# A change to a kernel

A Trainium2 kernel in raw Bass. Each change is traced through the code before it is run; then its result is given, and at the end why.

## The inputs

From the reference program:

~~~python
kernel_name = 'mk_conv_attn_hybrid_d4_conv_nchw512_r4_bdd4ac'
~~~

The reference program's inputs, by name, type and shape:

~~~text
x: float32 [2, 128, 16, 16]
L0_conv_wq: float32 [16, 128]
L0_conv_bq: float32 [16]
L0_conv_wk: float32 [16, 128]
L0_conv_bk: float32 [16]
L0_conv_wv: float32 [128, 128]
L0_conv_bv: float32 [128]
L0_conv_gamma_pos: float32 [1]
L0_conv_gamma_chan: float32 [1]
L0_conv_alpha: float32 [1]
L0_conv_beta: float32 [1]
L1_conv_weight: float32 [128, 128, 3, 3]
L1_conv_bias: float32 [128]
L1_conv_mask_weight: float32 [128]
L1_conv_filter: float32 [128, 1]
L2_attn_W_Q: float32 [128, 128]
L2_attn_b_Q: float32 [128]
L2_attn_W_K: float32 [128, 128]
L2_attn_b_K: float32 [128]
L2_attn_W_V: float32 [128, 128]
L2_attn_b_V: float32 [128]
L2_attn_W_O: float32 [128, 128]
L2_attn_b_O: float32 [128]
L2_ffn_Wr: float32 [8, 128]
L2_ffn_br: float32 [8]
L2_ffn_W1: float32 [8, 128, 256]
L2_ffn_b1: float32 [8, 256]
L2_ffn_W2: float32 [8, 256, 128]
L2_ffn_b2: float32 [8, 128]
L3_attn_l_in_w: float32 [384, 128]
L3_attn_l_in_b: float32 [384]
L3_attn_l_out_w: float32 [128, 128]
L3_attn_l_out_b: float32 [128]
L3_attn_g_in_w: float32 [384, 128]
L3_attn_g_in_b: float32 [384]
L3_attn_g_out_w: float32 [128, 128]
L3_attn_g_out_b: float32 [128]
L3_attn_ffn_w1: float32 [512, 128]
L3_attn_ffn_b1: float32 [512]
L3_attn_ffn_w2: float32 [128, 512]
L3_attn_ffn_b2: float32 [128]
L3_attn_ln1_g: float32 [128]
L3_attn_ln1_b: float32 [128]
L3_attn_ln2_g: float32 [128]
L3_attn_ln2_b: float32 [128]
L3_ffn_gate_w: float32 [128, 16]
L3_ffn_routing_bias: float32 [16]
L3_ffn_w1: float32 [16, 128, 1365]
L3_ffn_w2: float32 [16, 128, 1365]
L3_ffn_w3: float32 [16, 1365, 128]
L3_ffn_sw1: float32 [128, 1365]
L3_ffn_sw2: float32 [128, 1365]
L3_ffn_sw3: float32 [1365, 128]
~~~

## The kernel

This version passes the check below. Parts that the changes do not touch are left out, as marked.

~~~python
from contextlib import ExitStack
import concourse.bass as bass
from concourse import mybir
F32 = mybir.dt.float32
BF16 = mybir.dt.bfloat16
F32R = mybir.dt.float32r
ALU = mybir.AluOpType
ACT = mybir.ActivationFunctionType
AX = mybir.AxisListType
C = 128
B = 2
SIDE = 16
PIX = SIDE * SIDE
N = B * PIX
NT = N // 128
# ... lines 16 to 21 left out
E3, K3, H3 = 16, 4, 1365
HT = -(-H3 // 128)
H_LAST = H3 - (HT - 1) * 128
H_PAD = HT * 128
SLOTS = 128
HALF = SLOTS // 2
BLOCKS = -(-N // HALF)
STREAMS = {(0, 0): (0, 7, 8, 15), (1, 0): (14, 9, 6, 1), (0, 1): (13, 10, 5, 2), (1, 1): (3, 4, 11, 12)}
RUN = E3 // len(STREAMS)
MIN_PAIRS = 7
MAX_PAIRS = 20
NI = MAX_PAIRS + 2
STEPS3 = 2 * NI
ROW_ID, ROW_WEIGHT, ROW_EXPERT, ROW_W = C, C + 1, C + 1 + K3, C + 1 + 2 * K3
GROUPS = [(0, 4), (4, 8), (8, HT)]
# ... lines 37 to 46 left out
L3_COLS = [("g_in", 3 * C), ("l_in", 3 * C), ("g_out", 2 * C), ("l_out", 2 * C), ("ffn1", FF), ("ffn2", FT * C),
           ("g_bq", 2), ("l_bq", 2), ("g_bk", 1), ("l_bk", 1), ("ffn_b1", FT), ("gate", E3)]
ROWS = [("bv", C), ("bV", C), ("bO", C), ("br", E2), ("g_bv", C), ("l_bv", C), ("g_out_b", C), ("l_out_b", C), ("ffn_b2", C), ("ln1_g", C), ("ln1_b", C),
        ("ln2_g", C), ("ln2_b", C), ("routing_bias", E3)]
# ... lines 51 to 91 left out
BESIDE = {"denominators": {3: 0, UNITS_B + 1: 1}, "spread": {4: 0, UNITS_B + 3: 1}, "project": {UNITS_B + 4: 0}}
BESIDE_BANK = {("denominators", 0): 4, ("spread", 0): 4, ("denominators", 1): 5, ("spread", 1): 5, ("denominators", 2): 4,
             ("spread", 2): 0}
# ... lines 95 to 109 left out
def build(nc, x_in, conv_w, taps_w, att_w, experts2_w, b2_w, l3_w, rows_w, sw1_in, sw2_in, sw3_in, w1_in, w2_in, w3_in, sorted_rows, out):
    with ExitStack() as ctx:
        sems = {}
        def sem(name):
            if name not in sems:
                sems[name] = ctx.enter_context(nc.semaphore(name))
            return sems[name]
        def sb(name, shape, dt=F32):
            return ctx.enter_context(nc.sbuf_tensor(name, shape, dt))
# ... lines 119 to 121 left out
        late_room = sb("late_room", [128, LATE])
# ... lines 123 to 138 left out
        bank = [ctx.enter_context(nc.psum_tensor(f"bank{i}", [128, 512], F32)) for i in range(8)]
# ... lines 140 to 154 left out
        def row(name, mid=None):
            a, n = ROW_AT[name]
            r = rows[:, a:a + n]
            return r if mid is None else r.unsqueeze(1).broadcast_to([128, mid, n])
# ... lines 159 to 162 left out
        ones = sb("ones", [128, 128])
# ... lines 164 to 169 left out
        order = sb("order", [128, E3, E3])
        minus_expert = sb("minus_expert", [128, E3])
        before2 = sb("before2", [128, E2, E2])
        stream_at = sb("stream_at", [128, len(STREAMS), RUN])
        blank = sb("blank", [128, ROW_W])
        earlier_bf = sb("earlier_bf", [128, 128], BF16)
        ones_bf = sb("ones_bf", [128, 128], BF16)
        slot_no = sb("slot_no", [128, (BLOCKS + 1) * HALF])
        x0 = room("layers01", [128, B, PIX])
        q0 = room("layers01", [C8, N])
        k0 = room("layers01", [C8, N])
# ... lines 181 to 215 left out
        token_rows = sb("token_rows", [128, NT, ROW_W])
        y = [None if k == LN_END3 else token_rows[:, :, 0:C] if k == LN_FFN3 else sb(f"y{k}", [128, NT, C])
             for k in range(6)]
        yT = [None if k == LN_END3 else sb(f"yT{k}", [128, N]) for k in range(6)]
# ... lines 220 to 224 left out
        nothing = sb("nothing", [1, 1])
# ... lines 226 to 241 left out
        eqT = room("layer2", [128, N])
        rd2 = sb("rd2", [128, NT * HEADS])
        rden2 = room("layer2", [128, NT, HEADS, HD])
        num2 = room("layer2", [128, N])
        heads2 = room("layer2", [128, N])
# ... lines 247 to 254 left out
        comb2T = sb("comb2T", [E2, N])
        ew2 = [room("experts2", [128, EXPERT2_N]) for p in range(STEPS2)]
        h2 = late("early", [128, 4, N])
        q3 = [[room("keys", [128, N]) for half in range(2)] for s in "gl"]
        k3 = [room("keys", [128, N]) for s in "gl"]
# ... lines 260 to 269 left out
        hf3 = room("keys", [128, FT, N])
        lg3 = sb("lg3", [128, NT, E3])
        m3 = sb("m3", [128, NT])
        NS = len(STREAMS)
        e3 = sb("e3", [128, NT, K3])
        s3 = sb("s3", [128, NT])
        lgm3 = sb("lgm3", [128, NT, K3])
        best = sb("best", [128, NT, 8])
        best_at = sb("best_at", [128, NT, 8], mybir.dt.uint32)
        best_no = token_rows[:, :, ROW_EXPERT:ROW_EXPERT + K3]
        same = room("mixture", [128, NT, K3, E3])
# ... lines 281 to 286 stand in the diff
        chosen_no = sb("chosen_no", [128, NT * K3])
        row_base = sb("row_base", [128, NT * K3])
        row_no = sb("row_no", [128, NT * K3], mybir.dt.int32)
        halves = sb("halves", [128, E3])
        keys3 = sb("keys3", [128, E3])
        keys_left = sb("keys_left", [128, E3])
        ranked = sb("ranked", [128, E3])
        placed = room("mixture", [128, E3, E3])
# ... lines 295 to 304 left out
        plan_int = sb("plan_int", [1, 2, 2, NI, 2], mybir.dt.int32)
# ... lines 306 to 309 left out
        w3 = [[sb(f"w3_0{x}", [128, HT, C]) for x in range(2)], [late("late", [128, HT, C]) for x in range(2)]]
        silu = room("mixture", [128, 2, 512])
        hs = room("mixture", [128, 3, N])
        he = room("mixture", [128, 2, HT, SLOTS])
        xe = room("mixture", [128, 2, SLOTS])
        outT = room("mixture", [128, B, PIX])
        slot_rows = sb("slot_rows", [128, 2, ROW_W])
        spread = sb("spread", [128, 2, N], F32R)
# ... lines 318 to 320 left out
        slot_weights = sb("slot_weights", [128, K3])
# ... lines 322 to 324 left out
        def _(sp):
# ... lines 326 to 334 left out
            sp.dma_start(sorted_rows.rearrange("k p w -> p k w"), blank[:].unsqueeze(1).broadcast_to([128, STEPS3, ROW_W]))\
# ... lines 336 to 343 left out
            def load_down(p, x, a3):
                full = (HT - 1) * 128
                sp.dma_start(w3[p][x][:, 0:HT - 1, :], a3[0:full, :].rearrange("(t p) d -> p t d", p=128))\
                    .then_inc(sem(f"down_in{p}{x}"), 16)
                sp.dma_start(w3[p][x][0:H_LAST, HT - 1, :], a3[full:H3, :]).then_inc(sem(f"down_in{p}{x}"), 16)
            load_up(0, 0, sw1_in, sw2_in)
            load_down(0, 0, sw3_in)
            def up_weights(e):
                return (w1_in[bass.ds(e, 1), :, :].rearrange("e c h -> c (e h)"),
                        w2_in[bass.ds(e, 1), :, :].rearrange("e c h -> c (e h)"))
            def down_weights(e):
                return w3_in[bass.ds(e, 1), :, :].rearrange("e h d -> (e h) d")
            def expert(k, x):
                return sp.value_load(plan_int[0:1, 0, x, :, :].rearrange("a i l -> a (i l)")[:, bass.ds(k, 1)],
                                     min_val=0, max_val=E3 - 1)
            def is_other(k, x):
                return sp.value_load(plan_int[0:1, 1, x, :, :].rearrange("a i l -> a (i l)")[:, bass.ds(k, 1)],
                                     min_val=0, max_val=1)
            sp.wait_ge(sem("plan_ready"), 1)
# ... lines 363 to 370 left out
            sp.wait_ge(sem("sb_mm"), HT)
# ... lines 372 to 374 left out
            def load_rows(p, k):
                sp.wait_ge(sem("spread_ready"), k)
                sp.dma_start(slot_rows[:, p, :], sorted_rows[bass.ds(k, 1), :, :].rearrange("k p w -> (k p) w"))\
                    .then_inc(sem(f"rows_in{p}"), 16)
            def load_step(p, k):
# ... lines 380 to 383 left out
                for x in range(2):
                    with sp.If(other[x] > 0):
                        load_up(p, x, *up_weights(e[x]))
                    with sp.If(other[x] < 1):
                        sp.sem_inc(sem(f"up_in{p}{x}"), 32)
                sp.wait_ge(sem("down_mm"), k + 1)
                sp.sem_inc(sem("down_seen"), 1)
                for x in range(2):
                    with sp.If(other[x] > 0):
# ... lines 393 to 398 stand in the diff
                load_step(1, 2 * i)
                load_step(0, 2 * i + 1)
            single = sp.value_load(pairs_int[0:1, 1:2], min_val=0, max_val=1)
            with sp.If(single > 0):
                load_step(1, 2 * n_pairs)
            with sp.If(single < 1):
# ... lines 405 to 409 left out
        def _(pool):
            def select(out, pattern, base, mult, op, fill):
                return nc.gpsimd.affine_select(out=out, in_=out, compare_op=op, fill=fill, base=base, pattern=pattern,
                                               channel_multiplier=mult)
            made = [0]
            def make(ins):
                made[0] += 1
                ins.then_inc(sem("pool_step"), 1)
                pool.wait_ge(sem("pool_step"), made[0])
# ... lines 419 to 422 left out
            nc.gpsimd.memset(ones[:], 1.0).then_inc(sem("ident_made"), 1)
# ... lines 424 to 428 left out
            nc.gpsimd.iota(ramp[:], pattern=[[1, SIDE]], base=1, channel_multiplier=0,
# ... lines 430 to 446 left out
            make(select(edge_band[:], [[-HEADS, EDGE_K]], 2 * WINDOW * HEADS, 1, ALU.is_ge, MASKED))
            make(nc.gpsimd.tensor_copy(ident_bf[:], ident[:]))
            make(nc.gpsimd.memset(earlier_bf[:], 1.0))
            make(select(earlier_bf[:], [[1, 128]], -1, -1, ALU.is_ge, 0.0))
            make(nc.gpsimd.iota(slot_no[:], pattern=[[1, (BLOCKS + 1) * HALF]], base=0, channel_multiplier=0,
                                allow_small_or_imprecise_dtypes=True))
# ... lines 453 to 460 stand in the diff
            make(nc.gpsimd.memset(order[:], 0.0))
            for (x, l), ranks in STREAMS.items():
                for j, r in enumerate(ranks):
                    to = (2 * x + l) * RUN + j
                    make(nc.gpsimd.memset(order[:, to, r:r + 1], 1.0))
            pool.sem_inc(sem("masks_made"), 1)
# ... lines 467 to 470 left out
            make(nc.gpsimd.memset(vg[:], 0.0))
            make(nc.gpsimd.memset(vl[:], 0.0))
            make(nc.gpsimd.memset(vg[:, :, :, HD:HD + 1], 1.0))
            make(nc.gpsimd.memset(vl[:, :, :, HD:HD + 1], 1.0))
            pool.sem_inc(sem("values_made"), 1)
            pool.wait_ge(sem("plan_ready"), 1)
            for x in range(2):
                make(nc.gpsimd.memset(w1[1][x][:, H3:H_PAD], 0.0))
                make(nc.gpsimd.memset(w2[1][x][:, H3:H_PAD], 0.0))
            pool.wait_ge(sem("rows_blank"), 16)
            pool.wait_ge(sem("row_no_ready"), 1)
            every_row = sorted_rows.rearrange("k p w -> (k p) w")
            for t in range(NT):
                for c in range(K3):
# ... lines 485 to 493 stand in the diff
            tr = nc.tensor.transpose
            def keep_warm(b, products):
                for _ in range(products):
                    mm(bank[b][:, :], ones_bf[:], ones_bf[:].unsqueeze(1).broadcast_to([128, 4, 128]),
                       start=True, stop=True)
            pe.sem_inc(sem("expert2_mm"), CREDIT)
            pe.sem_inc(sem("down_mm"), 1)
            pe.sem_inc(sem("scatter_mm"), 1)
            pe.sem_inc(sem("b3_mm"), len(GROUPS))
# ... lines 503 to 641 left out
                pe.wait_ge(sem("heads2_ready"), t // 2 + 1)
                last = mm(bank[0][:, 128 * t:128 * t + 128], heads2[:, 128 * t:128 * t + 128], ca("WO"),
                          start=True, stop=True)
            last.then_inc(sem("att2_mm"), 1)
            ln_transpose(LN_FFN2, 4, spare=2)
            yt = yT[LN_FFN2]
# ... lines 648 to 654 stand in the diff
            pe.wait_ge(sem("eqT_ready"), 1)
            def hidden2(i, p):
                e = STEPS2 * i + p
                pe.wait_ge(sem(f"ew2_in{p}"), 16 * i + 16)
                pe.wait_ge(sem("h2_ready"), 2 * e + 2)
                for half in range(2):
# ... lines 661 to 711 left out
            def scores(u):
# ... lines 713 to 727 left out
                if kind == "l":
                    for r in range(ROWS4):
                        mm(bank[r][:, 0:2 * n], ident_bf[:], band[:].unsqueeze(1).broadcast_to([128, 2, n]),
# ... lines 731 to 801 left out
            def spread_quotients(n):
                pe.wait_ge(sem("rd3_ready"), n + 1)
                for q in range(4):
                    last = mm(bank[BESIDE_BANK["spread", n]][:, 128 * q:128 * q + 128],
# ... lines 806 to 830 left out
            def beside(u):
# ... lines 832 to 834 left out
                for n in (BESIDE["spread"].get(u),):
# ... lines 836 to 891 left out
                        last = mm(bank[0 if b else 6][:, 128 * t:128 * t + 128], hf3[:, f, token:token + 128],
                                  c3("ffn2")[:, C * f:C * f + C], start=(f == 0 and t == 0),
                                  stop=(f == FT - 1 and t == 1), skip_group_check=True)
                last.then_inc(sem("ffn3_mm"), 1)
            ln_transpose(LN_FFN3, 5, spare=1)
            yt = yT[LN_FFN3]
# ... lines 898 to 904 stand in the diff
                if t == 0:
                    pe.wait_ge(sem("up_in00"), 32)
                mm(bank[t % 2][:, :], w1[0][0][:, 128 * t:128 * t + 128], yt[:], start=True, stop=True)\
                    .then_inc(sem("sa_mm"), 1)
                mm(bank[2 + t % 2][:, :], w2[0][0][:, 128 * t:128 * t + 128], yt[:], start=True, stop=True)\
                    .then_inc(sem("sb_mm"), 1)
            def shared_down(t):
                m = 128 if t < HT - 1 else H_LAST
# ... lines 913 to 917 left out
            def places():
                pe.wait_ge(sem("chosen_ready"), 1)
                flat = chosen_bf[:].rearrange("p t e -> p (t e)")
                mm(bank[6][:, 0:NT * E3], earlier_bf[:], flat, start=True, stop=False, skip_group_check=True)
                for t in range(NT - 1):
                    mm(bank[6][:, E3 * (t + 1):E3 * NT].rearrange("p (t e) -> p t e", e=E3), ones_bf[:],
                       chosen_bf[:, t, :].unsqueeze(1).broadcast_to([128, NT - 1 - t, E3]),
                       start=False, stop=False, skip_group_check=True)
                for t in range(NT):
# ... lines 927 to 932 stand in the diff
            def scatter(p):
                mm(bank[7][:, :], ye_hi[:, p, :], spread[:, p, :], start=False, stop=False, skip_group_check=True)
                return mm(bank[7][:, :], ye_lo[:, p, :], spread[:, p, :], start=False, stop=False, skip_group_check=True)
# ... lines 936 to 948 stand in the diff
            shared_down(HT - 1).then_inc(sem("down_mm"), 1)
            def compute(p, k, uses, last_step=False):
                for x in range(2):
                    count = uses + (p == 0 and x == 0)
                    pe.wait_ge(sem(f"up_in{p}{x}"), 32 * count)
                pe.wait_ge(sem("xe_ready"), k + 1)
                for g, (t0, t1) in enumerate(GROUPS):
                    slot = (3 * (1 - p) + g) % 2
                    pe.wait_ge(sem("he_ready"), 3 * k + g + 1)
                    for w, b, name in ((w1, slot, "a3_mm"), (w2, 2 + slot, "b3_mm")):
                        for t in range(t0, t1):
                            for x in range(2):
                                to = SLOTS * (t - t0) + HALF * x
                                for r in (0, HALF):
                                    last = mm(bank[b][r:r + HALF, to:to + HALF],
                                              w[p][x][:, 128 * t + r:128 * t + r + HALF],
                                              xe[:, p, HALF * x:HALF * x + HALF], start=True, stop=True,
# ... lines 966 to 974 left out
                for t in range(HT):
# ... lines 976 to 978 left out
                    m = 128 if t < HT - 1 else H_LAST
                    for x in range(2):
                        r = HALF * x
                        last = mm(bank[5][r:r + HALF, 0:C], he[0:m, p, t, r:r + HALF], w3[p][x][0:m, t, :],
                                  start=(t == 0), stop=(t == HT - 1), tile_position=(0, r))
                last.then_inc(sem("down_mm"), 1)
            n_pairs = pe.value_load(pairs_int[0:1, 0:1], min_val=MIN_PAIRS, max_val=MAX_PAIRS)
# ... lines 986 to 988 left out
            single = pe.value_load(pairs_int[0:1, 1:2], min_val=0, max_val=1)
            with pe.If(single > 0):
                compute(1, 2 * n_pairs, n_pairs + 1, last_step=True)
                pe.wait_ge(sem("ye_ready"), 2 * n_pairs + 2)
                scatter(1).then_inc(sem("out_mm"), 1)
            with pe.If(single < 1):
                pe.wait_ge(sem("ye_ready"), 2 * n_pairs + 1)
                scatter(0).then_inc(sem("out_mm"), 1)
        @block.scalar
# ... lines 998 to 1005 stand in the diff
            act.wait_ge(sem("conv_in"), 16)
            act.wait_ge(sem("q0_mm"), 1)
            nc.scalar.activation(q0[:], bank[0][0:C8, :], ACT.Identity, bias=cc("bq")[0:C8, :]).then_inc(sem("q0_ready"), 1)
            act.wait_ge(sem("x0T_mm"), 1)
            copy(x0T[:].rearrange("p t c -> p (t c)"), bank[3][:, :]).then_inc(sem("x0T_ready"), 1)
            for b in range(B):
                act.wait_ge(sem("nmax0_ready"), b + 1)
                for t in range(2):
                    nc.scalar.activation(p0[:, b, t, :], bank[4 + b][:, PIX * t:PIX * t + PIX], ACT.Exp,
                                         bias=nmax0[:, b, t:t + 1], accum_out=sum0[:, b, t:t + 1])\
                        .then_inc(sem("exp0"), 1)
            act.wait_ge(sem("minc_ready"), 1)
            for b in range(B):
                nc.scalar.activation(pc[:, b, :], bank[6][:, C * b:C * b + C], ACT.Exp, bias=minc[:, b:b + 1], scale=-1.0,
                                     accum_out=sumc[:, b:b + 1]).then_inc(sem("expc"), 1)
# ... lines 1021 to 1028 stand in the diff
                nc.scalar.activation(nothing[:], ones[0:1, 0:1], func).then_inc(sem("act_prepared"), 1)
                prepared[0] += 1
                act.wait_ge(sem("act_prepared"), prepared[0])
            prepared = [0]
            def deviation(k):
                prepare(ACT.Sqrt)
                act.wait_ge(sem("lmv_ready"), k + 1)
                nc.scalar.activation(lsd[:, k, :], lmv[:, k, :, 1], ACT.Sqrt, bias=eps[:]).then_inc(sem("lsd_ready"), 1)
# ... lines 1037 to 1046 left out
            prepare(ACT.Exp)
            for b in range(B):
                act.wait_ge(sem("knmax_ready"), 1)
                nc.scalar.activation(ek[:, b, :], bank[0][:, PIX * b:PIX * b + PIX], ACT.Exp, bias=knmax[:, b:b + 1],
# ... lines 1051 to 1054 left out
            nc.scalar.activation(eq[:].rearrange("p t c -> p (t c)"), qs[:].rearrange("p g c -> p (g c)"), ACT.Exp)\
# ... lines 1056 to 1063 left out
            nc.scalar.activation(e2[:], lg2[:], ACT.Exp).then_inc(sem("exps_ready"), 1)
# ... lines 1065 to 1078 left out
            prepare(ACT.Exp)
# ... lines 1080 to 1089 left out
            def exps(u):
# ... lines 1091 to 1093 left out
                if kind == "e":
                    act.wait_ge(sem("nmax3_ready"), PART_AT[u] + 1)
                    nc.scalar.activation(p3[0:EDGE, u % 2, 0, 0:EDGE_K], bank[0][0:EDGE, 0:EDGE_K], ACT.Exp,
# ... lines 1097 to 1099 left out
                for r in range(ROWS4):
                    act.wait_ge(sem("nmax3_ready"), PART_AT[u] + r + 1)
                    for half in range(2):
                        last = nc.scalar.activation(p3[:, u % 2, r, m * half:m * half + m],
                                                    bank[r][:, m * half:m * half + m], ACT.Exp,
# ... lines 1105 to 1139 left out
            nc.scalar.activation(e3[:], lgm3[:], ACT.Exp).then_inc(sem("exps_ready"), 1)
            for t in range(HT):
# ... lines 1142 to 1145 left out
            def activate(p, k):
                for g, (t0, t1) in enumerate(GROUPS):
                    slot = (3 * (1 - p) + g) % 2
                    n = SLOTS * (t1 - t0)
# ... lines 1150 to 1158 left out
            n_pairs = act.value_load(pairs_int[0:1, 0:1], min_val=MIN_PAIRS, max_val=MAX_PAIRS)
# ... lines 1160 to 1162 left out
            single = act.value_load(pairs_int[0:1, 1:2], min_val=0, max_val=1)
# ... lines 1164 to 1166 left out
        def _(dve):
            tt = nc.vector.tensor_tensor
            ts = nc.vector.tensor_scalar
            stt = nc.vector.scalar_tensor_tensor
# ... lines 1171 to 1174 left out
            def settle(ins=None):
                if ins is not None:
                    note(ins)
                dve.wait_ge(sem("dve_step"), done[0])
            def flat(x):
                return x.rearrange("p a b -> p (a b)")
            dve.sem_inc(sem("y2_added"), CREDIT)
            dve.sem_inc(sem("he_ready"), CREDIT)
            dve.sem_inc(sem("ye_ready"), 1)
            dve.sem_inc(sem("spread_ready"), 1)
# ... lines 1185 to 1187 left out
            note(stt(mix[:, 2:3], cc("alpha"), 1.0, cc("beta"), ALU.add, ALU.add))
            settle(stt(mask_w[:], cc("filter"), 1.0, cc("mask_weight"), ALU.is_equal, ALU.mult))
            note(ts(mask_w[:], mask_w[:], -2.0 / (SIDE - 1), None, ALU.mult))
            dve.wait_ge(sem("k0_mm"), 1)
            ts(k0[:], bank[1][0:C8, :], cc("bk")[0:C8, :], None, ALU.add).then_inc(sem("k0_ready"), 1)
# ... lines 1193 to 1203 left out
            for b in range(B):
                dve.wait_ge(sem("exp0"), 2 * b + 2)
                settle(nc.vector.reciprocal(sum0[:, b, :], sum0[:, b, :]))
                settle(ts(sum0[:, b, :], sum0[:, b, :], mix[:, 0:1], None, ALU.mult))
                for t in range(2):
                    ts(p0[:, b, t, :], p0[:, b, t, :], sum0[:, b, t:t + 1], None, ALU.mult).then_inc(sem("p0_ready"), 2)
            dve.wait_ge(sem("expc"), B)
            settle(nc.vector.reciprocal(sumc[:], sumc[:]))
            settle(ts(sumc[:], sumc[:], mix[:, 1:2], None, ALU.mult))
            for b in range(B):
                ts(pc[:, b, :], pc[:, b, :], sumc[:, b:b + 1], None, ALU.mult).then_inc(sem("pc_ready"), 1)
            dve.wait_ge(sem("pcT_mm"), 1)
            nc.vector.tensor_copy(flat(pcT[:]), bank[2][:, 0:B * C]).then_inc(sem("pcT_ready"), 1)
            for b in range(B):
                dve.wait_ge(sem("layer0_mm"), b + 1)
                settle(stt(x1[:, b, :], x0[:, b, :], mix[:, 2:3], bank[7 - 4 * b][:, 0:PIX], ALU.mult, ALU.add))
# ... lines 1220 to 1222 left out
            dve.sem_inc(sem("moments_ready"), 1)
# ... lines 1224 to 1234 left out
            settle(tt(weighted[:].rearrange("p k b h -> p (k b) h"), sums[:].rearrange("p k b h -> p (k b) h"),
                      ramp[:].unsqueeze(1).broadcast_to([128, 2 * B, SIDE]), ALU.mult))
            dve.wait_ge(sem("group_mm"), 2)
            ts(gvar[:], bank[1][:, 0:B], EPS, None, ALU.add).then_inc(sem("gvar_ready"), 1)
            settle(nc.vector.tensor_reduce(moment[:], weighted[:], AX.X, ALU.add))
            note(stt(total[:], gm[:], -float(PIX), total[:], ALU.mult, ALU.add))
            note(stt(moment[:], gm[:].unsqueeze(1).broadcast_to([128, 2, B]), -float(SIDE * sum(range(SIDE + 1))),
                     moment[:], ALU.mult, ALU.add))
            dve.wait_ge(sem("gsd_ready"), 1)
            def newton(r, r0, sd, v, tmp):
                settle(nc.vector.reciprocal(r0, sd))
                settle(tt(tmp, r0, r0, ALU.mult))
                settle(stt(tmp, tmp, -0.5, v, ALU.mult, ALU.mult))
                settle(stt(r, tmp, 1.5, r0, ALU.add, ALU.mult))
            dve.wait_ge(sem("gvar_ready"), 1)
            newton(gr[:, 2, :], gr[:, 1, :], gr[:, 0, :], gvar[:], gr[:, 3, :])
            for b in range(B):
                note(ts(gn[:, b, :, :].rearrange("p h w -> p (h w)"), x1[:, b, :], gm[:, b:b + 1], gr[:, 2, b:b + 1],
                        ALU.subtract, ALU.mult))
            r = gr[:, 2, :]
            note(tt(moment[:], moment[:], r.unsqueeze(1).broadcast_to([128, 2, B]), ALU.mult))
            settle(tt(total[:], total[:], r, ALU.mult))
            settle(ts(total[:], total[:], 1e-9, None, ALU.max))
            settle(nc.vector.reciprocal(total[:], total[:]))
            settle(tt(mu[:], moment[:], total[:].unsqueeze(1).broadcast_to([128, 2, B]), ALU.mult))
            settle(ts(mu[:], mu[:], 1.0, float(SIDE), ALU.max, ALU.min))
            settle(ts(mu[:], mu[:], ROUND, ROUND, ALU.add, ALU.subtract))
            d = dist[:].rearrange("p k b h -> p (k b) h")
            settle(tt(d, ramp[:].unsqueeze(1).broadcast_to([128, 2 * B, SIDE]),
                      mu[:].rearrange("p k b -> p (k b)").unsqueeze(2).broadcast_to([128, 2 * B, SIDE]), ALU.subtract))
            settle(stt(d, d, -1.0, d, ALU.mult, ALU.max))
            note(ts(dist[:, 0, :, :], dist[:, 0, :, :], mask_w[:], 1.0, ALU.mult, ALU.add))
            settle(ts(dist[:, 1, :, :], dist[:, 1, :, :], mask_w[:], None, ALU.mult))
            dve.wait_ge(sem("pad_made"), 1)
            for b in range(B):
                settle(tt(mask[:, b, :, :], dist[:, 0, b, :].unsqueeze(2).broadcast_to([128, SIDE, SIDE]),
                          dist[:, 1, b, :].unsqueeze(1).broadcast_to([128, SIDE, SIDE]), ALU.add))
                settle(stt(mask[:, b, :, :], mask[:, b, :, :], -1.0, gn[:, b, :, :], ALU.max, ALU.mult))
                ts(pad[:, b, 1:1 + SIDE, 1:1 + SIDE], mask[:, b, :, :], 0.0, None, ALU.max).then_inc(sem("pad_ready"), 1)
            def add_conv(b):
                dve.wait_ge(sem("conv_mm"), b + 1)
                stt(x2[:, b, :], bank[1 if b else 2][:, 0:PIX], cc("conv_bias"), x1[:, b, :], ALU.add, ALU.add)\
# ... lines 1277 to 1279 left out
            def measure(k, src, tiles, gain=None):
# ... lines 1281 to 1285 left out
                if tiles[-1] == NT - 1:
                    last.then_inc(sem("lmv_ready"), 1)
                    dve.wait_ge(sem("lmv_ready"), k + 1)
                    note(ts(lve[:, k, :], lmv[:, k, :, 1], EPS, None, ALU.add))
                else:
                    settle(last)
                if gain is not None:
                    for t in tiles:
                        note(stt(z3[:, t, :], src(t), lmv[:, k, t, 0:1], gain, ALU.subtract, ALU.mult))
            def normalise(k, src, gain=None, shift=None, out=None, measured=0):
# ... lines 1296 to 1299 left out
                for t in range(NT):
                    if gain is None:
                        ins = ts(y[k][:, t, :], src(t), lmv[:, k, t, 0:1], lr[:, k, t:t + 1], ALU.subtract, ALU.mult)
                    else:
                        ins = stt((y[k] if out is None else out)[:, t, :], z3[:, t, :], lr[:, k, t:t + 1], shift(t),
# ... lines 1305 to 1322 left out
            ts(knmax[:], kmax[:], -1.0, None, ALU.mult).then_inc(sem("knmax_ready"), 1)
            settle(ts(kq[:], kmax[:], ca("bK"), ca("bQ"), ALU.add, ALU.add))
            dve.wait_ge(sem("ident_made"), 1)
            for b in range(B):
                ts(kqb[:, b, :], ones[:], kq[:, b:b + 1], None, ALU.mult).then_inc(sem("kqb_ready"), 1)
# ... lines 1328 to 1331 left out
            tt(qs[:], bank[1][:, :].rearrange("p (g c) -> p g c", c=HD),
               qmax[:].unsqueeze(2).broadcast_to([128, NT * HEADS, HD]), ALU.subtract).then_inc(sem("qs_ready"), 1)
# ... lines 1334 to 1337 left out
            for b in range(B):
                last = ts(ksum[:, b, :], head_mask[:], sek[:, b:b + 1], None, ALU.mult)
            last.then_inc(sem("kv_ready"), 1)
            dve.wait_ge(sem("kv_mm"), 1)
            tt(kv[:], bank[5][:, 0:B * C].rearrange("p (b c) -> p b c", b=B),
               head_block[:].unsqueeze(1).broadcast_to([128, B, C]), ALU.mult).then_inc(sem("kv_ready"), 1)
# ... lines 1344 to 1347 left out
            nc.vector.tensor_copy(rden2[:].rearrange("p t h c -> p (t h) c"),
                                  rd2[:].unsqueeze(2).broadcast_to([128, NT * HEADS, HD])).then_inc(sem("rden2_ready"), 1)
# ... lines 1350 to 1357 left out
            def logits(lg, b, n, bias, m):
                settle(tt(lg[:], bank[b][:, 0:NT * n].rearrange("p (t e) -> p t e", e=n), row(bias, NT), ALU.add))
                settle(nc.vector.tensor_reduce(m[:], lg[:], AX.X, ALU.max))
                return tt(lg[:], lg[:], m[:].unsqueeze(2).broadcast_to([128, NT, n]), ALU.subtract)
            def tiles(x, n):
                return x.rearrange("p (t e) f -> p t e f", t=NT)
            def compare(x, cmp, n):
                other = x[:].unsqueeze(2).broadcast_to([128, NT, n, n])
                own = x[:].unsqueeze(3).broadcast_to([128, NT, n, n])
                note(tt(tiles(cmp[:, 0, :, :], n), other, own, ALU.is_gt))
                settle(tt(tiles(cmp[:, 1, :, :], n), other, own, ALU.is_equal))
            def precede(cmp, earlier, n):
                settle(tt(tiles(cmp[:, 1, :, :], n), tiles(cmp[:, 1, :, :], n),
                          earlier[:].unsqueeze(1).broadcast_to([128, NT, n, n]), ALU.mult))
# ... lines 1372 to 1378 stand in the diff
            settle(nc.vector.reciprocal(s2[:], s2[:]))
            settle(tt(pr2[:], e2[:], s2[:].unsqueeze(2).broadcast_to([128, NT, E2]), ALU.mult))
            compare(pr2, cmp2, E2)
            precede(cmp2, before2, E2)
            rank(rank2, cmp2)
            stt(comb2[:], rank2[:], 2.0, pr2[:], ALU.is_lt, ALU.mult).then_inc(sem("comb2_ready"), 1)
            dve.wait_ge(sem("comb2_ready"), 1)
            nc.vector.tensor_copy(t4[:], t3[:]).then_inc(sem("t4_added"), 1)
            for part in (spread, ye_hi, ye_lo):
                note(ts(part[:, 0, :], slot_no[:, 0:part.shape[2]], 0.0, None, ALU.mult))
            with dve.Fori(0, E2 // STEPS2) as i:
                for p in range(STEPS2):
# ... lines 1391 to 1393 left out
                    for t in range(NT):
                        last = stt(t4[:, t, :], bank[2 + p % 2][:, 128 * t:128 * t + 128],
                                   comb2[:, t, bass.ds(e, 1)], t4[:, t, :], ALU.mult, ALU.add)
                    last.then_inc(sem("t4_added"), 1)
                    dve.wait_ge(sem("t4_added"), e + 2)
                    dve.sem_inc(sem("y2_added"), 1)
# ... lines 1400 to 1404 left out
            def keys(s):
                dve.wait_ge(sem("k3_mm"), s + 1)
                ts(k3[s][:], bank[5 + 2 * s][:, :], c3("gl"[s] + "_bk"), HD ** -0.5, ALU.add, ALU.mult)\
# ... lines 1408 to 1410 left out
            ts(q3[0][1][:], bank[4][:, :], pair_mask[:, 1:2], c3("g_bq")[:, 1:2], ALU.mult, ALU.add).then_inc(sem("q3_odd"), 1)
            keys(1)
            def values(dst, src, side, n):
                bias = row(side + "_bv").rearrange("p (h c) -> p h c", h=HEADS)
                return tt(dst, src.rearrange("p (t h c) -> p t h c", t=n, h=HEADS),
                          bias.unsqueeze(1).broadcast_to([128, n, HEADS, HD]), ALU.add)
# ... lines 1417 to 1419 left out
            def edge_queries():
                dve.wait_ge(sem("q3_ready"), 3)
                edge = WINDOWS[1][1]
                for half in range(2):
                    for b in range(B):
                        at = b * PIX + edge
                        last = tt(q_edge[:, b, :, :].rearrange("p q (r l) -> p q r l", l=2)[:, :, :, half],
                                  q3[1][half][:, at:at + EDGE_Q].unsqueeze(2).broadcast_to([128, EDGE_Q, HEADS // 2]),
                                  head_mask[:].rearrange("p (r l) -> p r l", l=2)[:, :, half].unsqueeze(1)
                                  .broadcast_to([128, EDGE_Q, HEADS // 2]), ALU.mult)
# ... lines 1430 to 1454 left out
            def invert(n):
# ... lines 1456 to 1459 left out
                nc.vector.tensor_copy(rd3_wide[:].rearrange("p q j c -> p (q j) c"),
                                      rd3[:].unsqueeze(2).broadcast_to([128, 16, 32])).then_inc(sem("rd3_ready"), 1)
            def divide(n):
                dve.wait_ge(sem("spread3_mm"), n + 1)
                tt(ob3[:, n // 2, n % 2, :, :].rearrange("p h q -> p (h q)"), bank[BESIDE_BANK["spread", n]][:, :],
                   o3[:, n % 2, :], ALU.mult).then_inc(sem("ob3_ready"), 1)
            def last_invert(half):
# ... lines 1467 to 1470 left out
                nc.vector.tensor_copy(rd3_wide[:, 2 * half:2 * half + 2, :, :].rearrange("p q j c -> p (q j) c"),
                                      rd3[:, cols].unsqueeze(2).broadcast_to([128, 8, 32])).then_inc(sem("rd3_ready"), 1)
# ... lines 1473 to 1498 left out
            for u, (kind, _, _) in enumerate(UNITS):
# ... lines 1500 to 1507 left out
                if u == 0:
                    dve.wait_ge(sem("values_made"), 1)
# ... lines 1510 to 1528 left out
            settle(tt(u3[:], y[LN_MID3][:], row("ffn_b2", NT), ALU.add))
            note(tt(t4[:], t4[:], row("ln2_b", NT), ALU.add))
            for b in range(B):
                own = u3[:, 2 * b:2 * b + 2, :]
                dve.wait_ge(sem("ffn3_mm"), b + 1)
                settle(tt(flat(own), bank[0 if b else 6][:, 0:PIX], flat(own), ALU.add))
                if b == 0:
# ... lines 1536 to 1542 stand in the diff
            settle()
            tt(lgm3[:], best[:, :, 0:K3], best[:, :, 0:1].broadcast_to([128, NT, K3]), ALU.subtract)\
                .then_inc(sem("logits_ready"), 1)
            def choose_experts():
                for t in range(NT):
                    note(nc.vector.max_index(best_at[:, t, :], best[:, t, :], lg3[:, t, :]))
                settle()
                settle(nc.vector.tensor_copy(best_no, best_at[:, :, 0:K3]))
                note(nc.vector.tensor_copy(chosen_no[:].rearrange("p (t c) -> p t c", c=K3), best_at[:, :, 0:K3]))
                settle(tt(same[:], slot_no[:, 0:E3].unsqueeze(1).unsqueeze(1).broadcast_to([128, NT, K3, E3]),
                          best_no.unsqueeze(3).broadcast_to([128, NT, K3, E3]), ALU.is_equal))
                settle(nc.vector.tensor_reduce(chosen[:], same[:].rearrange("p t c e -> p t e c"), AX.X, ALU.add))
                nc.vector.tensor_copy(chosen_bf[:], chosen[:]).then_inc(sem("chosen_ready"), 1)
            def shared(t):
                dve.wait_ge(sem("sb_mm"), t + 1)
                dve.wait_ge(sem("s_silu"), t + 1)
                if t >= 3:
                    dve.wait_ge(sem("shared_down"), t - 2)
                tt(hs[:, t % 3, :], bank[2 + t % 2][:, :], silu[:, t % 2, :], ALU.mult).then_inc(sem("hs_ready"), 1)
            def weigh():
                dve.wait_ge(sem("exps_ready"), 2)
                settle(nc.vector.tensor_reduce(s3[:], e3[:], AX.X, ALU.add))
                settle(nc.vector.reciprocal(s3[:], s3[:]))
                note(tt(token_rows[:, :, ROW_WEIGHT:ROW_WEIGHT + K3], e3[:],
                        s3[:].unsqueeze(2).broadcast_to([128, NT, K3]), ALU.mult))
            def find_places():
# ... lines 1569 to 1577 stand in the diff
                settle(tt(in_run[:], chosen_no[:].unsqueeze(2).broadcast_to([128, NT * K3, NS * RUN]),
                          flat(run_expert[:]).unsqueeze(1).broadcast_to([128, NT * K3, NS * RUN]), ALU.is_equal))
                settle(tt(in_run[:], in_run[:], flat(run_base[:]).unsqueeze(1).broadcast_to([128, NT * K3, NS * RUN]),
                          ALU.mult))
                settle(nc.vector.tensor_reduce(row_base[:], in_run[:], AX.X, ALU.add))
                tt(row_no[:], row_base[:], flat(place[:]), ALU.add).then_inc(sem("row_no_ready"), 1)
            def rank_experts():
                dve.wait_ge(sem("places_mm"), 1)
                settle(ts(halves[:], bank[6][:, E3 * NT:E3 * NT + E3], 1.0 / HALF, (HALF - 1) / (2.0 * HALF), ALU.mult, ALU.add))
                settle(ts(halves[:], halves[:], ROUND, ROUND, ALU.add, ALU.subtract))
                settle(stt(keys3[:], halves[:], float(E3), minus_expert[:], ALU.mult, ALU.add))
                settle(nc.vector.max(ranked[:, 0:8], keys3[:]))
                settle(nc.vector.match_replace(keys_left[:], ranked[:, 0:8], keys3[:], -float(2 * E3)))
                settle(nc.vector.max(ranked[:, 8:E3], keys_left[:]))
                settle(tt(placed[:], order[:], ranked[:].unsqueeze(1).broadcast_to([128, E3, E3]), ALU.mult))
                settle(nc.vector.tensor_reduce(run_key[:], placed[:], AX.X, ALU.add))
            def lay_runs():
                n, k = flat(run_halves[:]), flat(run_expert[:])
                settle(ts(n, run_key[:], 1.0 / E3, (E3 - 1) / (2.0 * E3), ALU.mult, ALU.add))
                settle(ts(n, n, ROUND, ROUND, ALU.add, ALU.subtract))
                note(stt(k, n, float(E3), run_key[:], ALU.mult, ALU.subtract))
# ... lines 1599 to 1603 left out
                settle(tt(reach[:], slot_no[:, 0:NI].unsqueeze(1).unsqueeze(3).broadcast_to([128, NS, NI, RUN - 1]),
                          run_end[:, :, 0:RUN - 1].unsqueeze(2).broadcast_to([128, NS, NI, RUN - 1]), ALU.is_ge))
# ... lines 1606 to 1609 left out
            def plan_experts():
                settle(tt(moved[:], reach[:], run_next[:].unsqueeze(2).broadcast_to([128, NS, NI, RUN - 1]), ALU.mult))
                settle(nc.vector.tensor_reduce(past[:], moved[:], AX.X, ALU.add))
                settle(tt(by_stream(0), streams(past[:]), streams(run_expert[:, :, 0:1]).broadcast_to([128, 2, 2, NI]),
                          ALU.add))
                settle(tt(plan[:, 1, :, 1:NI, :], plan[:, 0, :, 1:NI, :], plan[:, 0, :, 0:NI - 1, :], ALU.not_equal))
                settle(nc.vector.tensor_copy(plan_int[:].rearrange("p q x i l -> p (q x i l)"),
                                             plan[0:1, :, :, :, :].rearrange("p q x i l -> p (q x i l)")))
                dve.sem_inc(sem("plan_ready"), 1)
            def count_pairs():
                for x in range(2):
                    part = slice(HALF * x, HALF * x + HALF)
                    note(nc.vector.tensor_copy(slot_expert[part, :], plan[part, 0, x, :, :].rearrange("p i l -> p (i l)")))
                settle(tt(longest[:], run_end[:, 0:2, RUN - 1], run_end[:, 2:4, RUN - 1], ALU.max))
                note(stt(pairs[:, 0:1], longest[:, 0:1], -1.0, longest[:, 1:2], ALU.add, ALU.max))
                settle(tt(pairs[:, 1:2], longest[:, 0:1], longest[:, 1:2], ALU.is_gt))
                settle(nc.vector.tensor_copy(pairs_int[:], pairs[0:1, :]))
                dve.sem_inc(sem("pairs_ready"), 1)
            def copy_tokens(p, k, first=False):
                dve.wait_ge(sem("xe_mm"), k + 1)
                if not first:
                    dve.wait_ge(sem("ye_ready"), k)
                nc.vector.tensor_copy(xe[:, p, :], bank[4][:, 0:SLOTS])
                stt(slot_weights[:], slot_rows[:, p, ROW_EXPERT:ROW_EXPERT + K3], slot_expert[:, bass.ds(k, 1)],
                    slot_rows[:, p, ROW_WEIGHT:ROW_WEIGHT + K3], ALU.is_equal, ALU.mult,
# ... lines 1635 to 1641 stand in the diff
                for g, (t0, t1) in enumerate(GROUPS):
                    slot = (3 * (1 - p) + g) % 2
                    n = SLOTS * (t1 - t0)
                    dve.wait_ge(sem("b3_mm"), len(GROUPS) + 3 * k + g + 1)
                    dve.wait_ge(sem("silu_ready"), 3 * k + g + 1)
                    tt(he[:, p, t0:t1, :].rearrange("p t s -> p (t s)"), bank[2 + slot][:, 0:n], silu[:, slot, 0:n],
                       ALU.mult).then_inc(sem("he_ready"), 1)
# ... lines 1649 to 1653 left out
                stt(ye_lo[:, p, :], bank[5][:, 0:C], slot_weight[:, p:p + 1], ye_hi[:, p, :], ALU.mult, ALU.subtract)\
# ... lines 1655 to 1658 left out
            shared(0)
            rank_experts()
            shared(1)
            lay_runs()
            shared(2)
            plan_experts()
            find_places()
            shared(3)
# ... lines 1667 to 1674 stand in the diff
                multiply(1, 2 * i)
                multiply(0, 2 * i + 1)
            single = dve.value_load(pairs_int[0:1, 1:2], min_val=0, max_val=1)
            with dve.If(single > 0):
                multiply(1, 2 * n_pairs, last_step=True)
            dve.wait_ge(sem("out_mm"), 1)
            nc.vector.tensor_copy(flat(outT[:]), bank[7][:, :]).then_inc(sem("out_ready"), 1)
def launch_arrays(inputs):
# ... lines 1683 to 1692 left out
    def scalar(v):
        return np.broadcast_to(v.reshape(1, 1), (128, 1))
# ... lines 1695 to 1741 left out
def kernel(**inputs):
# ... lines 1743 to 1749 left out
    sorted_rows = nc.dram_tensor("sorted_rows", (STEPS3, SLOTS, ROW_W), F32, kind="Internal").ap()
    build(nc, *args, sorted_rows, out)
    got = run_bass_kernel_spmd(nc, [arrays], core_ids=[0])
    return got.results[0]["out"].reshape(B, C, SIDE, SIDE)
~~~

## The check

Each version is built for the chip and then run in the instruction-level simulator with its race detector on. The run must end, and the outputs must be finite and agree with the reference within bounds. A version can fail by a data race, a semaphore race, a deadlock, NaN or inf, wrong values, a read of memory that it has not written, or a refusal by the build. The simulator fills memory that was never written with NaN and refuses most reads of bytes that still belong to an earlier tile. The race detector takes semaphore waits and drains, with what follows from them, as order. Queue order serves between TensorE's matmuls and transposes, except in the row-tile case below; on another engine it does not order a compute instruction's write after an earlier compute instruction's read, whatever the distance. It also counts as data races, when nothing orders them, two engines on one PSUM bank and 32-partition quadrant, reads included; two matmuls from different row tiles of one tiling mode into one bank and quadrant; and two Pool instructions in which different Q7 cores both read or both write the same 16 partitions, the cores being counted from each operand's start partition. A wait on an engine's compute instruction covers its earlier compute instructions. Most reads of SBUF or PSUM bytes last written under another tensor's name are refused, padding included.

## Change 1, to the kernel above

~~~diff
--- before.py
+++ after.py
@@ -281,6 +281,8 @@
         chosen = sb("chosen", [128, NT, E3])
         chosen_bf = sb("chosen_bf", [128, NT, E3], BF16)
         place = sb("place", [128, NT, K3])
+        place_of = sb("place_of", [128, NT, E3])
+        pick = sb("pick", [128, 2, NT, SLOTS])
         place_blocks = sb("place_blocks", [128, NT, K3])
         run_base = sb("run_base", [128, NS, RUN])
         in_run = room("mixture", [128, NT * K3, NS * RUN])
@@ -393,6 +395,7 @@
                         load_down(p, x, down_weights(e[x]))
                     with sp.If(other[x] < 1):
                         sp.sem_inc(sem(f"down_in{p}{x}"), 32)
+            sp.wait_ge(sem("rows_sorted"), 16 * NT * K3)
             sp.wait_ge(sem("pairs_ready"), 1)
             n_pairs = sp.value_load(pairs_int[0:1, 0:1], min_val=MIN_PAIRS, max_val=MAX_PAIRS)
             with sp.Fori(1, n_pairs) as i:
@@ -453,8 +456,7 @@
             make(nc.gpsimd.iota(minus_expert[:], pattern=[[-1, E3]], base=0, channel_multiplier=0,
                                 allow_small_or_imprecise_dtypes=True))
             make(nc.gpsimd.memset(blank[:], 0.0))
-            make(nc.gpsimd.memset(blank[:, ROW_ID:ROW_ID + 1], -1.0))
-            make(nc.gpsimd.iota(token_rows[:, :, ROW_ID:ROW_ID + 1], pattern=[[128, NT], [0, 1]], base=0,
+            make(nc.gpsimd.iota(token_rows[:, :, ROW_ID:ROW_ID + 1], pattern=[[128, NT], [0, 1]], base=1,
                                 channel_multiplier=1, allow_small_or_imprecise_dtypes=True))
             make(nc.gpsimd.iota(stream_at[:], pattern=[[HALF, 2], [SLOTS, 2], [0, RUN]], base=0, channel_multiplier=0,
                                 allow_small_or_imprecise_dtypes=True))
@@ -485,9 +487,6 @@
                     at = t * K3 + c
                     nc.gpsimd.indirect_dma_start(every_row, bass.IndirectOffsetOnAxis(ap=row_no[:, at:at + 1], axis=0),
                                                  token_rows[:, t, :], None).then_inc(sem("rows_sorted"), 16)
-            pool.wait_ge(sem("rows_sorted"), 16 * NT * K3)
-            for k in range(2):
-                nc.gpsimd.dma_start(slot_rows[:, 1 - k, :], sorted_rows[k, :, :]).then_inc(sem("first_rows_in"), 16)
         @block.tensor
         def _(pe):
             mm = nc.tensor.matmul
@@ -648,7 +647,7 @@
             for t in range(NT):
                 wait_turned(LN_FFN2, t // 2)
                 last = mm(bank[1][:, E2 * t:E2 * t + E2], yt[:, 128 * t:128 * t + 128], ca("Wr"), start=True, stop=True)
-            last.then_inc(sem("route2_mm"), 1)
+            last.then_inc(sem("route_mm"), 1)
             pe.wait_ge(sem("heads2_ready"), B)
             wait_turned(LN_FFN2, B - 1)
             pe.wait_ge(sem("kv_ready"), 2)
@@ -898,7 +897,7 @@
             for t in range(NT):
                 wait_turned(LN_FFN3, t // 2)
                 last = mm(bank[4][:, E3 * t:E3 * t + E3], yt[:, 128 * t:128 * t + 128], c3("gate"), start=True, stop=True)
-            last.then_inc(sem("route3_mm"), 1)
+            last.then_inc(sem("route_mm"), 1)
             def shared_up(t):
                 if t >= 2:
                     pe.wait_ge(sem("hs_ready"), t - 1)
@@ -927,6 +926,12 @@
                     last = mm(bank[6][:, E3 * NT:E3 * NT + E3], ones_bf[:], chosen_bf[:, t, :],
                               start=False, stop=(t == NT - 1), skip_group_check=True)
                 last.then_inc(sem("places_mm"), 1)
+            def gather_first(k):
+                pe.wait_ge(sem("pick_ready"), 2 * k + 2)
+                for t in range(NT):
+                    last = mm(bank[5 + k][:, 0:ROW_W], pick[:, k, t, :], token_rows[:, t, :], start=(t == 0),
+                              stop=(t == NT - 1))
+                last.then_inc(sem("first_rows_mm"), 1)
             def turn_rows(p, k, uses):
                 pe.wait_ge(sem(f"rows_in{p}"), 16 * uses)
                 tr(bank[4][:, 0:SLOTS], slot_rows[:, p, 0:C], ident[:]).then_inc(sem("xe_mm"), 1)
@@ -936,13 +941,16 @@
             for t in range(HT):
                 shared_up(t)
                 if t == 1:
+                    places()
                     for q in range(NT):
                         mm(bank[7][:, 128 * q:128 * q + 128], t5[:, q, :], ident[:], start=(q == 0), stop=False,
                            skip_group_check=True)
-                    places()
+                if t == HT - 1:
+                    for k in range(2):
+                        gather_first(k)
                 if t >= 1:
                     shared_down(t - 1).then_inc(sem("shared_down"), 1)
-            pe.wait_ge(sem("first_rows_in"), 32)
+            pe.wait_ge(sem("first_rows_in"), 2)
             for p in range(2):
                 pe.sem_inc(sem(f"rows_in{p}"), 16)
             turn_rows(1, 0, 1)
@@ -998,8 +1006,8 @@
         def _(act):
             nc.scalar.dma_start(conv[:], conv_w).then_inc(sem("conv_in"), 16)
             act.wait_ge(sem("ident_made"), 1)
-            nc.scalar.activation(nothing[:], ones[0:1, 0:1], ACT.Exp).then_inc(sem("exp_loaded"), 1)
-            act.wait_ge(sem("exp_loaded"), 1)
+            nc.scalar.activation(nothing[:], ones[0:1, 0:1], ACT.Exp).then_inc(sem("table_loaded"), 1)
+            act.wait_ge(sem("table_loaded"), 1)
             act.sem_inc(sem("h2_ready"), 2 * CREDIT)
             def copy(dst, src):
                 return nc.scalar.activation(dst, src, ACT.Copy)
@@ -1021,8 +1029,8 @@
             for b in range(B):
                 act.wait_ge(sem("p0T_mm"), b + 1)
                 copy(p0T[:, b, :, :].rearrange("p t n -> p (t n)"), bank[b][:, :]).then_inc(sem("p0T_ready"), 1)
-            nc.scalar.activation(nothing[:], ones[0:1, 0:1], ACT.Sqrt).then_inc(sem("act_prepared0"), 1)
-            act.wait_ge(sem("act_prepared0"), 1)
+            nc.scalar.activation(nothing[:], ones[0:1, 0:1], ACT.Sqrt).then_inc(sem("table_loaded"), 1)
+            act.wait_ge(sem("table_loaded"), 2)
             act.wait_ge(sem("gvar_ready"), 1)
             nc.scalar.activation(gr[:, 0, :], gvar[:], ACT.Sqrt).then_inc(sem("gsd_ready"), 1)
             def prepare(func):
@@ -1372,7 +1380,7 @@
                 settle(tt(cmp[:, 0, :, :], cmp[:, 0, :, :], cmp[:, 1, :, :], ALU.add))
             def rank(out, cmp):
                 settle(nc.vector.tensor_reduce(out[:].rearrange("p t e -> p (t e)"), cmp[:, 0, :, :], AX.X, ALU.add))
-            dve.wait_ge(sem("route2_mm"), 1)
+            dve.wait_ge(sem("route_mm"), 1)
             logits(lg2, 1, E2, "br", m2).then_inc(sem("logits_ready"), 1)
             dve.wait_ge(sem("exps_ready"), 1)
             settle(nc.vector.tensor_reduce(s2[:], e2[:], AX.X, ALU.add))
@@ -1536,7 +1544,7 @@
                     measure(LN_END3, tiles_of(u3), range(NT // B), gain=row("ln2_g"))
             normalise(LN_END3, tiles_of(u3), gain=row("ln2_g"), shift=lambda t: t4[:, t, :], out=t5, measured=NT // B)
             normalise(LN_FFN3, tiles_of(t5))
-            dve.wait_ge(sem("route3_mm"), 1)
+            dve.wait_ge(sem("route_mm"), 2)
             settle(tt(lg3[:], bank[4][:, 0:NT * E3].rearrange("p (t e) -> p t e", e=E3), row("routing_bias", NT), ALU.add))
             for t in range(NT):
                 note(nc.vector.max(best[:, t, :], lg3[:, t, :]))
@@ -1569,9 +1577,19 @@
                 settle(tt(same[:], same[:], bank[6][:, 0:NT * E3].rearrange("p (t e) -> p t e", e=E3).unsqueeze(2)
                           .broadcast_to([128, NT, K3, E3]), ALU.mult))
                 settle(nc.vector.tensor_reduce(place[:], same[:], AX.X, ALU.add))
+                settle(stt(place_of[:], bank[6][:, 0:NT * E3].rearrange("p (t e) -> p t e", e=E3), 1.0, chosen[:],
+                           ALU.add, ALU.mult))
+                settle(ts(place_of[:], place_of[:], -1.0, None, ALU.add))
                 settle(ts(place_blocks[:], place[:], 1.0 / HALF, (1 - HALF) / (2.0 * HALF), ALU.mult, ALU.add))
                 settle(ts(place_blocks[:], place_blocks[:], ROUND, ROUND, ALU.add, ALU.subtract))
                 note(stt(place[:], place_blocks[:], float(2 * SLOTS - HALF), place[:], ALU.mult, ALU.add))
+            def choose_first(k, x):
+                e = dve.value_load(plan_int[0:1, 0, x, 0, k:k + 1], min_val=0, max_val=E3 - 1)
+                tt(pick[:, k, :, HALF * x:HALF * x + HALF], slot_no[:, 0:HALF].unsqueeze(1).broadcast_to([128, NT, HALF]),
+                   place_of[:, :, bass.ds(e, 1)].broadcast_to([128, NT, HALF]), ALU.is_equal).then_inc(sem("pick_ready"), 1)
+            def copy_first(k):
+                dve.wait_ge(sem("first_rows_mm"), k + 1)
+                nc.vector.tensor_copy(slot_rows[:, 1 - k, :], bank[5 + k][:, 0:ROW_W]).then_inc(sem("first_rows_in"), 1)
             def find_rows():
                 settle(tt(run_base[:], run_end[:], run_halves[:], ALU.subtract))
                 settle(stt(run_base[:], run_base[:], float(2 * SLOTS), stream_at[:], ALU.mult, ALU.add))
@@ -1635,7 +1653,7 @@
                     accum_out=slot_weight[:, p:p + 1]).then_inc(sem("xe_ready"), 1)
             def spread_slots(p, k):
                 dve.wait_ge(sem("scatter_mm"), k + 1)
-                ts(spread[:, p, :], slot_no[:, 0:N], slot_rows[:, p, ROW_ID:ROW_ID + 1], None, ALU.is_equal)\
+                ts(spread[:, p, :], slot_no[:, 1:N + 1], slot_rows[:, p, ROW_ID:ROW_ID + 1], None, ALU.is_equal)\
                     .then_inc(sem("spread_ready"), 1)
             def multiply(p, k, last_step=False):
                 dve.wait_ge(sem("down_mm"), k + 1)
@@ -1667,8 +1685,14 @@
             find_rows()
             shared(4)
             count_pairs()
-            for t in range(5, HT):
-                shared(t)
+            for k in range(2):
+                for x in range(2):
+                    shared(5 + 2 * k + x)
+                    choose_first(k, x)
+            shared(9)
+            for k in range(2):
+                copy_first(k)
+            shared(10)
             copy_tokens(1, 0, first=True)
             n_pairs = dve.value_load(pairs_int[0:1, 0:1], min_val=MIN_PAIRS, max_val=MAX_PAIRS)
             with dve.Fori(0, n_pairs) as i:
~~~

### Trace

1. Hunks in order.
   - New SBUF tensors `place_of` [128,4,16] and `pick` [128,2,4,128], fp32.
   - SP gains `sp.wait_ge(sem("rows_sorted"), 16 * NT * K3)`.
   - Pool drops the -1 id fill in `blank`, and the id iota base becomes 1.
   - Pool loses its own `rows_sorted` wait and the two DMAs into `slot_rows`.
   - `route2_mm` and `route3_mm` become `route_mm` (two hunks on PE, two on DVE).
   - PE gains `gather_first` (banks 5 and 6, `pick_ready`, `first_rows_mm`).
   - `places()` moves ahead of the bank 7 products. `gather_first` runs at t=10. The `first_rows_in` wait goes from 32 to 2.
   - ACT: `exp_loaded` and `act_prepared0` become `table_loaded`, waits 1 and 2.
   - DVE: `place_of` is computed, `choose_first` and `copy_first` are added, `spread_slots` uses `slot_no[:, 1:N + 1]`, and the tail calls are interleaved.

2. Space: `pick` adds 2·4·128·4 = 4096 B and `place_of` adds 256 B per partition. Many allocations are left out, so the total cannot be formed. This stays a small unknown.

3. Merged semaphores. PE increments `route_mm` once per layer, and DVE waits for 1, then 2. Could the second increment satisfy the first wait? The second comes after the layer 3 work, which needs the DVE results that follow the first wait, so no. `table_loaded` is incremented and awaited by ACT alone: to 1, wait 1, then to 2, wait 2. The old names do not occur in the printed lines.

4. Ids. Tokens now carry 128t+p+1, that is 1..512. `slot_no` has (8+1)·64 = 576 columns, and the slice 1:513 is inside. Column n holds n+1 and matches token n. An empty slot has id 0, which no column equals. Blank DRAM rows are all zero, giving id 0 and weight 0. Expert column 0 may match expert 0, but the product with weight 0 is 0. Both the gathered and the loaded rows have this form.

5. Does the gathered row equal the row the DMA used to bring? `run_base` is 256·(blocks before) + `stream_at`, where `stream_at` = 64x + 128l. In the first block of a stream a token goes to row 128l + 64x + place. `pick[:, k, t, 64x + s]` is 1 where place is s for the expert in `plan_int[0, x, 0, k]`. Step k=0 is (i=0, l=0) and k=1 is (i=0, l=1), which is the flat index SP's `expert(k, x)` uses. If the first expert of a run is empty, `reach` moves the plan on at i=0, so block 0 still belongs to the named expert. Places 64 and up match no `slot_no[:, 0:HALF]` value.

6. `place_of` = (count+1)·chosen − 1: -1 for unchosen experts, the place for chosen ones. `bank[6][:, 0:64]` is its only PSUM input and `chosen` is in SBUF, which VectorE may take. `settle` separates the two instructions. Bank 6 is read after `places_mm`, because `rank_experts` precedes `find_places` on DVE.

7. `choose_first` loads a register from `plan_int`. The writer is a DVE copy inside `settle`, so its completion has been waited for. The `bass.ds(e, 1)` slice is on a free dimension, like `comb2[:, t, bass.ds(e, 1)]`, with e at most 15. The broadcast to 64 gives step 0 on a source, and both inputs start at partition 0.

8. Matmul operands: lhsT `pick[:, k, t, :]` [128,128] and rhs `token_rows[:, t, :]` [128,137], both fp32. The output is 137 columns, under 512. The matmul reads every column of a token row, even where `pick` is zero, so each column needs a writer. 0..127 is `y[LN_FFN3]`, 128 the Pool iota, 129..132 `weigh`, 133..136 `best_no`. The call to `weigh` is left out. Its absence before `row_no_ready` would already break the scatter, which reads whole rows, and `find_rows` precedes `choose_first`. The Pool iota is before `values_made`, which DVE awaits at u=0, and `pick_ready` carries that order to PE. In `pick`, x=0 and x=1 cover 0:64 and 64:128 for every t.

9. Banks 5 and 6. Does `shared_down` use bank 5? Its lines are left out. Its result must join the t5 products in bank 7, since no printed DVE line reads a shared result from bank 5 and only bank 7 is copied to `outT`. `gather_first(1)` overwrites bank 6 with a start. DVE reads bank 6 in `rank_experts` and `find_places`, both before `pick_ready` reaches 4. While DVE copies bank 5, PE writes bank 6, another bank. The first later write of bank 5, in `compute`, follows the PE wait on `first_rows_in` ≥ 2.

10. Could the group check refuse the start in bank 6, since columns 0:64 in `places` never get stop=True? Those products carry `skip_group_check=True`. The same shape exists in bank 0: ffn3's t=0 columns never stop, and `shared_up(0)` then starts there with no skip. So no refusal is expected.

11. `places()` moved up. It waits `chosen_ready`, which DVE gives before `shared(0)`. The bank 7 products now come after a stronger wait, and `shared_down(0)` still follows both.

12. Deadlock run. DVE order: shared(5), choose, shared(6), choose, shared(7), choose, shared(8), choose, shared(9), copies, shared(10). PE at t=10: `shared_up(10)` waits `hs_ready` ≥ 9, given by shared(8). `gather_first` waits for 2 and 4, and the fourth `pick_ready` follows shared(8) with no further PE input. shared(9) needs `sb_mm` ≥ 10 (from t=9) and `shared_down` ≥ 7 (from t=7). The copies need `first_rows_mm` 1 and 2, which PE gives before `shared_down(9)`. Then shared(10) needs `sb_mm` 11 and `shared_down` ≥ 8, from t=8. No cycle appears.

13. Same-engine read on DVE: `copy_first` writes `slot_rows` and `copy_tokens` reads it without a settle. The Trainium skill's VectorE page says the DRAIN does not protect such a read. Here `copy_tokens` first waits `xe_mm` ≥ 1. That increment is on a transpose issued after PE waited `first_rows_in` ≥ 2, which is the completion of both copies. Step 1's reads are covered too.

14. Removed Pool waits. They ordered the scatters before the SP reads of `sorted_rows`. SP now waits all 16·16 = 256, the full count of the 16 DMAs, before the loop that starts with `load_step(1, 2)`. The DMA page of the Trainium skill says the full increment means landed data. `load_rows(1, 2)` also waits `spread_ready` ≥ 2, after `spread_slots(1, 0)`, so the reload of `slot_rows[:, 1]` follows the DVE reads. The rows_sorted wait cannot starve Pool: it needs `plan_ready`, `rows_blank` and `row_no_ready`, none from later SP work. Whether lines 363 to 374 load the weights of steps 0 and 1 is not printed, but their counts are untouched.

15. `pool_step` counts follow `made[0]`, so the dropped `make` shifts nothing in the printed lines.

16. Weighing: no fault was met. The riskiest new access is DVE reading `slot_rows` soon after writing it, closed by `dve.wait_ge(sem("xe_mm"), k + 1)` through PE's `first_rows_in` wait. What remains open is the unseen space total and the left-out lines. The forecast is a pass.

Verdict before the run: it passes the check (chance of passing: 85 in 100).

### Result

The version failed with a data race.

~~~text
RaceCondition: Single-core race (core 0)
READ(late_room) without proper synchronization with prior op WRITE(late_room) which is Pool instruction #65, but this READ is only synchronized with Pool instructions through #64.
Prior Instruction I-762 :  PL Memset wait:S[plan_ready]>=1 out=[dt.float32@late_room_set+1365:[[8704, 128], [1, 43]]] mode=Const constant=0  update:S[pool_step]++1
Current Instruction I-2015 :  PE Matmult out=[dt.float32@bank0_set+33024:[[512, 64], [1, 64]]] in=[dt.float32@shared_room_set+6888:[[13312, 128], [1, 64]], dt.float32@late_room_set+1344:[[8704, 128], [1, 64]]] start_tensor_calc=True stop_tensor_calc=True tile_size=(128, 64) tile_position=(0, 64) 
~~~

## Trying a fix

The prior write, Pool #65, sets 43 columns from 1365 of `late_room`: the pad H3:H_PAD of `w1[1][0]`. The current read is PE's `compute(1, 0)` at x=0, t=10, r=64: columns 1344 to 1407, output at bank 0 partition 64, column 256. PE's Pool order ends at #64. Before the change, Pool issued the DMAs counted by `first_rows_in` after it had waited for these pad memsets in each `make`, so PE's wait for 32 covered them. The change lets only DVE increment that semaphore; `plan_ready` starts the memsets but nothing reports their end to PE before step 0. All four pads of `w1[1][x]` and `w2[1][x]` are exposed. Pool must report after the last `make`, before PE's first step. One more count on `first_rows_in` does it without another semaphore and without waiting for the scatters.

~~~diff
--- before.py
+++ after.py
@@ -480,4 +480,5 @@
                 make(nc.gpsimd.memset(w1[1][x][:, H3:H_PAD], 0.0))
                 make(nc.gpsimd.memset(w2[1][x][:, H3:H_PAD], 0.0))
+            pool.sem_inc(sem("first_rows_in"), 1)
             pool.wait_ge(sem("rows_blank"), 16)
             pool.wait_ge(sem("row_no_ready"), 1)
@@ -951,5 +952,5 @@
                 if t >= 1:
                     shared_down(t - 1).then_inc(sem("shared_down"), 1)
-            pe.wait_ge(sem("first_rows_in"), 2)
+            pe.wait_ge(sem("first_rows_in"), 3)
             for p in range(2):
                 pe.sem_inc(sem(f"rows_in{p}"), 16)
~~~

Each `make` waits for its memset, so Pool's increment follows all four pads. The count of 3 is reached only by that increment and both DVE copies, in any order, so PE has both orders. Pool needs only `plan_ready` here, which DVE gives before `find_rows`, so no cycle arises. No space or semaphore is added. The remaining risk is a later fault hidden by this one, in the reloads from `sorted_rows` or in the values; a pass is likely. Chance of passing: 88 in 100.

The patched version passed the check.

The run confirms that the patched version, not run on a chip, passes with PE's wait at 3. It cures the fault: Pool's increment follows four completed memsets, and PE waits for it before `turn_rows(1, 0, 1)`. Nothing of the change is given up, though PE's transposes now wait for pads that only `compute` reads. The message reports one pad; the other three follow from the code. No run tested a pad alone, and no other printed place needs mending.

## Why change 1 failed

The deciding rule, stated by the check and borne out by the message, is that a read on one engine needs a wait that reaches the write on another.

Before the change, each `make` waited through `pool_step` and the two `slot_rows` DMAs came later on Pool, so `pe.wait_ge(sem("first_rows_in"), 32)` protected the pads as well as the rows.

The accesses are unordered on a chip too, but the result should survive (not run): pad columns feed only output rows 85 to 127 of the last tile, and `he[0:m, p, t, r:r + HALF]` with m=85 never reads them.

The trace in hindsight. Step 14 failed. It said of the removed Pool waits: "They ordered the scatters before the SP reads of `sorted_rows`." It took that for all they did, although the pad memsets are printed just above the scatters. The question to ask was who writes columns `H3:H_PAD` of `w1[1]` and `w2[1]`, and which wait brings `compute(1, 0)` past that write. `xe_ready` leads back to DVE, `first_rows_in` now does as well, and `up_in10` and `up_in11` count the loads or SP's credits. Later steps with p=1 inherit the order through SP's `rows_sorted` wait and `rows_in1`; step 0 does not.

Step 8 used `values_made` for the id iota, correctly, but that increment precedes the memsets. Step 9 followed the new `first_rows_in` wait only for bank 5, and step 13 only for `slot_rows`. Step 16's "no fault was met" rests on that gap.

To carry over. When a semaphore's increments move from one engine to another, list every earlier access of the old engine that the wait used to cover, pad memsets included, and find for each what now orders it before the first later access that conflicts with it.
